# A change to a kernel

A Trainium2 kernel in raw Bass. Each change is traced through the code before it is run; then its result is given, and at the end why.

## The inputs

The reference program's inputs, by name, type and shape:

~~~text
L0_attn_a_x: float32 [2, 2048, 512]
L0_attn_a_W_rvk: float32 [1536, 512]
L0_attn_a_W_out: float32 [512, 512]
L0_attn_a_time_decay: float32 [512]
L0_attn_a_time_first: float32 [512]
L0_attn_b_in_proj_w: float32 [2048, 512]
L0_attn_b_conv_w: float32 [1024, 1, 4]
L0_attn_b_conv_b: float32 [1024]
L0_attn_b_x_proj_w: float32 [160, 1024]
L0_attn_b_dt_proj_w: float32 [1024, 128]
L0_attn_b_dt_proj_b: float32 [1024]
L0_attn_b_A_log: float32 [1024, 16]
L0_attn_b_D_param: float32 [1024]
L0_attn_b_out_proj_w: float32 [512, 1024]
L0_ffn_lut: float32 [16]
L0_ffn_gate_idx: int32 [1376, 512]
L0_ffn_up_idx: int32 [1376, 512]
L0_ffn_down_idx: int32 [512, 1376]
~~~

## The kernel

This version passes the check below. Parts that the changes do not touch are left out, as marked.

~~~python
from contextlib import ExitStack
import concourse.bass as bass
from concourse import mybir
ALU = mybir.AluOpType
ACT = mybir.ActivationFunctionType
F32 = mybir.dt.float32
I32 = mybir.dt.int32
P = 128
CH = 256
TT = CH // P
# ... lines 11 to 16 stand in the diff
F2_STAT = 1
F2_NORM = 27
F1_RES = 34
F2_EVAC = 36
F2_SILU = (41, 44, 47, 50, 53, 55)
MULT = -1
M_STAT = 56
M_NORM = 58
F2_RES = 62
def hybrid_block_kernel(
    nc, x, w_rvk, w_out, decay, first, idx, lut, w_in, conv_w, conv_b, w_x, w_dt, b_dt, a_log, d_skip, w_o, inner, out
):
    N, H = x.shape
    KH = H // P
    NC = N // CH
    SEQ = NC // 2
    E = w_in.shape[1] // 2
    ME = E // P
    S = a_log.shape[2]
    R = w_dt.shape[0]
    KC = conv_w.shape[2]
    IN = inner
    MI = -(-IN // P)
    LAST = IN - (MI - 1) * P
    GU = KH * IN
    WF = 2 * GU + MI * H
    PIECES = WF // DEC
    NP = (MI + 1) // 2
    NE = S * ME // 2
    assert WF == idx.shape[1] and WF % DEC == 0 and PIECES == 2 * NC and R == P and KC == 4
    def least(n):
        return max(n, 0) if isinstance(n, int) else n
    x_t = x.rearrange("(c t p) d -> c p t d", t=TT, p=P)
    out_t = out.rearrange("(c t p) d -> c p t d", t=TT, p=P)
    x1_d = nc.dram_tensor("x1_scratch", (N, H), F32, kind="Internal").ap().rearrange("(c t p) d -> c p t d", t=TT, p=P)
    x2_d = nc.dram_tensor("x2_scratch", (N, H), F32, kind="Internal").ap().rearrange("(c t p) d -> c p t d", t=TT, p=P)
    bc_d = nc.dram_tensor("bc_scratch", (NC, 2, S, CH), F32, kind="Internal").ap()
    with ExitStack() as ctx:
        sem = lambda name: ctx.enter_context(nc.semaphore(name))
        def buf(stack, name, shape, dt=F32):
            return stack.enter_context(nc.sbuf_tensor(name, [P] + shape, dt))
# ... lines 58 to 60 left out
        wd = wffn[:, 2 * GU:WF].rearrange("p (k n) -> p k n", k=MI)
        ident = buf(ctx, "ident", [P])
# ... lines 63 to 88 left out
        with ExitStack() as pa:
# ... lines 90 to 109 left out
            M = buf(pa, "M", [KH, CH])
# ... lines 111 to 117 left out
            trP = pa.enter_context(nc.psum_tensor("trP", [P, KH, CH], F32))
            rvkP = [pa.enter_context(nc.psum_tensor(f"rvkP{s}", [P, KH, CH], F32)) for s in range(2)]
            outP = pa.enter_context(nc.psum_tensor("outP", [P, TT, H], F32))
# ... lines 121 to 131 left out
            def _(sp):
# ... lines 133 to 141 left out
                def store_piece(c, more):
                    for h in range(2):
# ... lines 144 to 147 left out
                        if more:
# ... lines 149 to 178 left out
            def _(pool):
                nc.gpsimd.memset(ident[:], 0.0).then_inc(ident_zero, 1)
                nc.gpsimd.memset(mhalf[:], -0.5).then_inc(const_ready, 1)
                pool.wait_ge(ident_zero, 1)
                nc.gpsimd.affine_select(out=ident[:], in_=ident[:], compare_op=ALU.not_equal, fill=1.0, base=0,
# ... lines 184 to 188 left out
                def step(c, s, front, back):
# ... lines 190 to 192 left out
                    if back:
# ... lines 194 to 202 left out
                        nc.gpsimd.tensor_tensor(M[:], EK[:], vv[s][:], ALU.mult).then_inc(a_kv, 1)
                        pool.wait_ge(a_mix, c + 1)
                        pool.wait_ge(a_kv, c + 1)
                        nc.gpsimd.tensor_tensor(vv[s][:], MB[:], vv[s][:], ALU.mult).then_inc(a_bv, 1)
                        pool.wait_ge(a_pq, 2 * KH * (c + 1))
                        nc.gpsimd.tensor_tensor(Z[:], MA[:], pX[:, :, 0:CH], ALU.mult).then_inc(a_oldp, 1)
# ... lines 209 to 211 left out
                        nc.gpsimd.tensor_tensor(Z[:], Z[:], sg[s][:], ALU.mult).then_inc(a_nsig, 1)
# ... lines 213 to 215 left out
                        nc.gpsimd.tensor_tensor(MB[:], M[:], MA[:], ALU.mult).then_inc(a_nt, 1)
                        pool.wait_ge(a_rec, c + 1)
                        pool.wait_ge(a_out, c)
                        nc.gpsimd.tensor_tensor(yT[:], Z[:], MB[:], ALU.mult).then_inc(a_y, 1)
                steps_a(step, pool)
            @block.scalar
            def _(act):
                act.wait_ge(par_loaded, 80)
                nc.scalar.activation(dec[:], dec[:], ACT.Exp).then_inc(setup_step, 1)
                def step(c, s, front, back):
                    f, sf = c + 1, 1 - s
                    if front:
                        act.wait_ge(a_tr, f + 1)
                        act.wait_ge(a_rvk, 3 * f)
                        nc.scalar.activation(xnT[:], trP[:], ACT.Copy).then_inc(a_xnT, 1)
# ... lines 231 to 248 left out
                    if front:
# ... lines 250 to 252 left out
                        nc.scalar.activation(kk[sf][:], rvkP[sf][:], ACT.Copy).then_inc(a_evac, 1)
                    if back:
                        act.wait_ge(a_den, c + 1)
                        act.wait_ge(a_oldp, c + 1)
                        nc.scalar.activation(MA[:], M[:], ACT.Ln).then_inc(a_ln, 1)
                        act.wait_ge(a_ln, c + 1)
                        nc.scalar.activation(MA[:], MA[:], ACT.Exp, scale=-1.0).then_inc(a_r0, 1)
                    if front:
# ... lines 261 to 265 left out
                        nc.scalar.activation(vv[sf][:], rvkP[sf][:], ACT.Copy).then_inc(a_evac, 1)
                steps_a(step, act)
            @block.tensor
            def _(pe):
                pe.wait_ge(const_ready, 2)
                pe.wait_ge(par_loaded, 80)
                def product(c):
                    pe.wait_ge(a_y, c + 1)
                    pe.wait_ge(a_resid, c)
                    for t in range(TT):
                        for k in range(KH):
                            last = nc.tensor.matmul(outP[:, t, :], yT[:, k, t * P:(t + 1) * P], wo1[:, k, :],
                                                    start=(k == 0), stop=(k == KH - 1))
                    last.then_inc(a_out, 1)
                def step(c, s, front, back):
                    f, sf = c + 1, 1 - s
                    if front:
                        pe.wait_ge(a_xn, TT * (f + 1))
                        pe.wait_ge(a_xnT, f)
                        for k in range(KH):
                            for t in range(TT):
                                last = nc.tensor.transpose(trP[:, k, t * P:(t + 1) * P], xn[:, t, k * P:(k + 1) * P], ident[:])
                        last.then_inc(a_tr, 1)
                    if back and not (isinstance(c, int) and c == 0):
                        product(c - 1)
                    if front:
                        pe.wait_ge(a_xnT, f + 1)
                        for g, part in enumerate((2, 0, 1)):
                            pe.wait_ge(a_evac, least(3 * f + g - 1))
                            for m in range(KH):
                                for k in range(KH):
                                    last = nc.tensor.matmul(rvkP[(sf + g) % 2][:, m, :], wr[:, k, part * H + m * P:part * H + (m + 1) * P],
                                                            xnT[:, k, :], start=(k == 0), stop=(k == KH - 1))
                            last.then_inc(a_rvk, 1)
# ... lines 300 to 302 left out
            def _(dve):
# ... lines 304 to 312 left out
                V.tensor_scalar(dec[:], dec[:], -1.0, None, ALU.mult).then_inc(setup_step, 1)
                lutI = lutS[:].bitcast(I32).rearrange("p (a b) -> p a b", b=2)
                V.tensor_tensor(lutX[:], lutI[:, :, 0], lutI[:, :, 1], ALU.bitwise_xor)
                V.tensor_scalar(nfst[:], fst[:], -1.0, None, ALU.mult).then_inc(setup_step, 1)
                dve.wait_ge(setup_step, 4)
                def alone(semaphore, count):
                    dve.wait_ge(semaphore, count)
                    V.memset(tick[:], 0.0)
                def decode(c, h):
# ... lines 322 to 326 left out
                    def pick(dst, b, src, k=0):
                        if k:
                            alone(dec_step, 18 * q + k)
                        return V.copy_predicated(dst[:], bit[b][:], src[:])
# ... lines 331 to 352 left out
                def resid(c):
                    dve.wait_ge(a_out, c + 1)
                    dve.wait_ge(xr_loaded, 16 * (c + 1))
                    V.tensor_tensor(XR[:], outP[:], XR[:], ALU.add).then_inc(a_resid, 1)
# ... lines 357 to 366 left out
                def norm(g, s):
                    dve.wait_ge(a_rstd, g + 1)
                    dve.wait_ge(a_tr, g)
                    for t in range(TT):
                        V.tensor_scalar(xn[:, t, :], X[s][:, t, :], mv[:, t, 0:1], rstd[:, t:t + 1],
                                        ALU.subtract, ALU.mult).then_inc(a_xn, 1)
                def step(c, s, front, back):
# ... lines 374 to 381 left out
                    if back:
# ... lines 383 to 385 left out
                        V.tensor_scalar(oX[:, :, 0:1], oX[:, :, CH:CH + 1], keep[:, bass.ds(c, 1)], floor[:, bass.ds(c, 1)],
                                        ALU.mult, ALU.add).then_inc(a_carry, 1)
                        V.tensor_scalar(pX[:, :, 0:1], pX[:, :, CH:CH + 1], keep[:, bass.ds(c, 1)], None, ALU.mult).then_inc(a_carry, 1)
                        V.tensor_scalar(qX[:, :, 0:1], qX[:, :, CH:CH + 1], keep[:, bass.ds(c, 1)], None, ALU.mult).then_inc(a_carry, 1)
# ... lines 390 to 398 left out
                        for m in range(KH):
                            V.tensor_tensor_scan(pX[:, m, 1:CH + 1], EO[:, m, :], M[:, m, :], pX[:, m, 0:1], ALU.mult, ALU.add).then_inc(a_pq, 1)
                            V.tensor_tensor_scan(qX[:, m, 1:CH + 1], EO[:, m, :], EK[:, m, :], qX[:, m, 0:1], ALU.mult, ALU.add).then_inc(a_pq, 1)
                        dve.wait_ge(a_mix, c + 1)
                        dve.wait_ge(a_pq, 2 * KH * (c + 1))
                        V.tensor_tensor(M[:], MA[:], qX[:, :, 0:CH], ALU.mult).then_inc(a_old, 1)
                        dve.wait_ge(a_old, c + 1)
                        V.tensor_tensor(M[:], M[:], MB[:], ALU.add).then_inc(a_den, 1)
                        if not (isinstance(c, int) and c == 0):
                            resid(c - 1)
                        more = front and not (isinstance(c, int) and c == NC - 2)
                        if more:
# ... lines 411 to 413 left out
                        if more:
                            norm(c + 2, s)
                        dve.wait_ge(a_nt, c + 1)
                        V.scalar_tensor_tensor(MB[:], MB[:], 2.0, MA[:], ALU.subtract, ALU.mult, reverse0=True).then_inc(a_rec, 1)
                steps_a(step, dve)
                resid(NC - 1)
        win = buf(ctx, "win", [KH, 2 * E])
        wx = buf(ctx, "wx", [ME, R + 2 * S])
        wdt = buf(ctx, "wdt", [E])
        wo = buf(ctx, "wo", [ME, H])
        cw = buf(ctx, "cw", [ME, KC])
        cb = buf(ctx, "cb", [ME])
        bdt = buf(ctx, "bdt", [ME])
        dsk = buf(ctx, "dsk", [ME])
        A = buf(ctx, "A", [ME, S])
        XM = buf(ctx, "XM", [TT, H])
        X3 = buf(ctx, "X3", [TT, H])
        nrm = buf(ctx, "nrm", [TT, H])
        nT = buf(ctx, "nT", [KH, CH])
        hT = buf(ctx, "hT", [MI, CH])
        U = buf(ctx, "U", [ME, CH])
        delta = buf(ctx, "delta", [ME, CH])
        yacc = buf(ctx, "yacc", [ME, CH])
        sgm = buf(ctx, "sgm", [ME, CH])
        bcS = buf(ctx, "bcS", [CH])
        dtl = buf(ctx, "dtl", [CH])
        xext = [buf(ctx, f"xext{s}", [2, CH + KC - 1]) for s in range(2)]
        cc = buf(ctx, "cc", [ME, KC - 1])
        hc = buf(ctx, "hc", [S, ME])
# ... lines 443 to 445 left out
        W = [ctx.enter_context(nc.psum_tensor(f"W{s}", [P, 4, CH], F32)) for s in range(2)]
        D = ctx.enter_context(nc.psum_tensor("D", [P, ME, CH], F32))
# ... lines 448 to 453 left out
        n_tr, n_T = sem("n_tr"), sem("n_T")
        f_gu, f_silu, f_h, f_out, f_res = sem("f_gu"), sem("f_silu"), sem("f_h"), sem("f_out"), sem("f_res")
        m_x, m_ext, m_tap, m_in, m_conv, m_cc = sem("m_x"), sem("m_ext"), sem("m_tap"), sem("m_in"), sem("m_conv"), sem("m_cc")
        m_u, m_skip, m_g, m_sg, m_bc, m_bcS = sem("m_u"), sem("m_skip"), sem("m_g"), sem("m_sg"), sem("m_bc"), sem("m_bcS")
        m_dt, m_dtl, m_dp, m_abs, m_relu = sem("m_dt"), sem("m_dtl"), sem("m_dp"), sem("m_abs"), sem("m_relu")
        m_exp, m_ln, m_delta, m_du = sem("m_exp"), sem("m_ln"), sem("m_delta"), sem("m_du")
        s_dA, s_dBu, s_scan, s_hc = sem("s_dA"), sem("s_dBu"), sem("s_scan"), sem("s_hc")
        s_prod, s_hC, s_acc = sem("s_prod"), sem("s_hC"), sem("s_acc")
        m_y, m_out, m_res = sem("m_y"), sem("m_out"), sem("m_res")
        def early(i):
            return ("F1", 1) if isinstance(i, int) and i == 0 else ("F1", i + 2)
        def late(i):
            return ("F1", 2) if isinstance(i, int) and i == 0 else ("F2", i - 1)
        norms, ffns, loads = [("F1", 0), ("M", 0)], [("F1", 0)], [("x1", 0)]
        for i in range(NC):
            norms += [early(i)] * (i + 2 < NC) + [late(i)] + [("M", i + 1)] * (i + 1 < NC)
            ffns += [early(i)] * (i + 2 < NC) + [late(i)]
            loads += [("x1", i + 2)] * (i + 2 < NC) + [("x2", i + 1)] * (0 < i < NC - 1)
        norms, ffns = norms + [("F2", NC - 1)], ffns + [("F2", NC - 1)]
        def number(order, kind, chunk):
            if isinstance(chunk, int):
                return order.index((kind, chunk))
            lo = {"F1": 3, "F2": 0, "M": 2, "x1": 3, "x2": 2}[kind]
            at = [order.index((kind, n)) for n in range(lo, lo + NC - 3)]
            step = at[1] - at[0]
            assert at == list(range(at[0], at[-1] + 1, step))
            return chunk * step + (at[0] - lo * step)
        norm_no = lambda kind, chunk: number(norms, kind, chunk)
        ffn_no = lambda kind, chunk: number(ffns, kind, chunk)
        load_no = lambda kind, chunk: number(loads, kind, chunk)
        def steps_b(step, eng):
            step(0, False, True, True)
            with eng.Fori(1, NC - 2) as i:
                step(i, True, True, True)
            step(NC - 2, True, False, True)
            step(NC - 1, True, False, False)
        def places(f1):
            if f1:
# ... lines 492 to 497 stand in the diff
            @block.sync
            def _(sp):
                sp.dma_start(XM[:], x1_d[0]).then_inc(xm_loaded, 16)
                for t, d in ((A, a_log), (cw, conv_w), (cb, conv_b), (bdt, b_dt), (dsk, d_skip)):
                    sp.dma_start(t[:], d).then_inc(small_loaded, 16)
                sp.dma_start(X3[:], x1_d[1]).then_inc(x3_loaded, 16)
                sp.dma_start(win[:], w_in.rearrange("(k p) n -> p k n", p=P)).then_inc(wts_loaded, 16)
                sp.dma_start(wx[:], w_x.rearrange("(k p) n -> p k n", p=P)).then_inc(wts_loaded, 16)
                sp.dma_start(wdt[:], w_dt).then_inc(wts_loaded, 16)
                sp.dma_start(wo[:], w_o.rearrange("(k p) n -> p k n", p=P)).then_inc(wts_loaded, 16)
                def keep_x2(i, rows_):
                    sp.wait_ge(f_res, ffn_no("F1", i) + 1)
                    sp.wait_ge(small_loaded, 80)
                    sp.dma_start(x2_d[i], rows_[:]).then_inc(x2_stored, 16)
                def load_x2(i, stored):
                    sp.wait_ge(x2_stored, 16 * stored)
                    sp.wait_ge(small_loaded, 80)
                    sp.dma_start(XM[:], x2_d[i]).then_inc(xm_loaded, 16)
                def step(i, back, f1, more):
                    if f1:
                        sp.wait_ge(n_done, TT * (norm_no("M", i) + 1))
                        sp.wait_ge(small_loaded, 80)
                        sp.dma_start(XM[:], x1_d[i + 2]).then_inc(xm_loaded, 16)
                    elif more:
                        sp.wait_ge(n_done, TT * (norm_no("M", i) + 1))
                        load_x2(i + 1, NC)
                    sp.wait_ge(m_bcS, i + 1)
                    sp.wait_ge(small_loaded, 80)
                    sp.dma_start(bc_d[i].rearrange("a n t -> (a n) t"), bcS[0:2 * S, :]).then_inc(bc_stored, 16)
                    sp.wait_ge(bc_stored, 16 * (i + 1))
                    sp.wait_ge(small_loaded, 80)
                    for n in range(S):
# ... lines 530 to 533 left out
                        if n == 10 and f1:
                            if back:
                                keep_x2(i + 2, XM)
                            else:
                                keep_x2(1, X3)
                        if n == 12 and f1 and back:
                            load_x2(i + 1, i + 3)
                    if not back:
                        keep_x2(2, XM)
                        sp.wait_ge(n_done, TT * (norm_no("M", 1) + 1))
                        sp.wait_ge(x2_stored, 16 * 3)
                    if back:
                        sp.wait_ge(f_res, ffn_no("F2", i - 1) + 1)
                        sp.wait_ge(small_loaded, 80)
                        sp.dma_start(out_t[i - 1], X3[:]).then_inc(out_stored, 16)
                        sp.wait_ge(out_stored, 16 * i)
                        sp.wait_ge(small_loaded, 80)
                    sp.dma_start(X3[:], x2_d[i]).then_inc(x3_loaded, 16)
                keep_x2(0, XM)
                sp.wait_ge(x2_stored, 16)
                steps_b(step, sp)
                sp.wait_ge(f_res, ffn_no("F2", NC - 1) + 1)
                sp.dma_start(out_t[NC - 1], X3[:]).then_inc(out_stored, 16)
                sp.wait_ge(out_stored, 16 * NC)
            @block.gpsimd
            def _(pool):
                def root(L):
                    pool.wait_ge(n_veps, L + 1)
                    pool.wait_ge(n_done, TT * L)
                    nc.gpsimd.tensor_tensor(rstd[:], veps[:], mhalf[:], ALU.pow).then_inc(n_rstd, 1)
                def step(i, back, f1, more):
                    at = places(f1)
                    if f1:
                        root(norm_no(*early(i)))
                    def outer(e):
                        n, j = divmod(e, 4)
                        slot = n % 3
                        if j == 0:
                            pool.wait_ge(bc_loaded[slot], 16 * ((6 if slot == 0 else 5) * i + n // 3 + 1))
                        if e < 4:
                            pool.wait_ge(m_du, 4 * i + e + 1)
                        else:
                            pool.wait_ge(s_scan, 2 * NE * i + 2 * (e - 3))
                        nc.gpsimd.tensor_tensor(dBu[e % 4][:], U[:, 2 * j:2 * j + 2, :], BC[slot][:, 0:1, :].to_broadcast([P, 2, CH]),
                                                ALU.mult).then_inc(s_dBu, 1)
                    def add(e):
                        n, j = divmod(e, 4)
                        r = 3 * n + j
                        pool.wait_ge(s_prod, NE * i + e + 1)
                        if r == 0:
                            pool.wait_ge(m_skip, ME * (i + 1))
                        if r >= 3:
                            pool.wait_ge(s_acc, 3 * S * i + r - 2)
                        y = yacc[:, 2 * j:2 * j + 2, :]
                        nc.gpsimd.tensor_tensor(y, y, prod[r % 2][:], ALU.add).then_inc(s_acc, 1)
                    for e in range(4):
                        outer(e)
                    for e in range(NE):
                        if e + 4 < NE:
                            outer(e + 4)
                        if e % 4 < 3:
                            add(e)
                        if e == F2_STAT:
                            root(norm_no(*late(i)))
                        if more and e == at["m_stat"]:
                            root(norm_no("M", i + 1))
                for L in range(2):
                    root(L)
                steps_b(step, pool)
                root(norm_no("F2", NC - 1))
# ... lines 604 to 613 stand in the diff
                    else:
# ... lines 615 to 628 stand in the diff
                        for h in range(2):
                            m = 2 * q + h
                            N_.activation(U[:, m, :], src[:, a + h, :], ACT.Identity, bias=cb[:, m:m + 1],
                                          scale=cw[:, m, KC - 1:KC]).then_inc(m_tap, 1)
                    for q in range(ME // 2):
# ... lines 634 to 643 stand in the diff
                    for m in range(ME):
                        N_.activation(yacc[:, m, :], U[:, m, :], ACT.Identity, scale=dsk[:, m:m + 1]).then_inc(m_skip, 1)
                    act.wait_ge(s_scan, 2 * NE * i)
                    at = places(f1)
                    for k in range(ME // 2 + 2):
                        if k < 4:
                            act.wait_ge(m_dp, 4 * i + k + 1)
                            for h in range(2):
                                m = 2 * k + h
                                N_.activation(dBu[k][:, h, :], D[:, m, :], ACT.Abs, bias=bdt[:, m:m + 1]).then_inc(m_abs, 1)
                        if 1 <= k < 5:
                            act.wait_ge(m_abs, ME * i + 2 * k)
                            N_.activation(dBu[k - 1][:], dBu[k - 1][:], ACT.Exp, scale=-1.0).then_inc(m_exp, 1)
                        if k >= 2:
                            act.wait_ge(m_exp, 4 * i + k - 1)
                            N_.activation(dBu[k - 2][:], dBu[k - 2][:], ACT.Ln, bias=1.0).then_inc(m_ln, 1)
                    for e in range(NE):
                        n, j = divmod(e, 4)
                        if e >= 4:
                            act.wait_ge(s_prod, NE * i + e - 3)
                        else:
                            act.wait_ge(m_delta, 4 * i + e + 1)
                        for m in (2 * j, 2 * j + 1):
                            N_.activation(D[:, m, :], delta[:, m, :], ACT.Exp, scale=A[:, m, n:n + 1]).then_inc(s_dA, 1)
                        for h in range(2):
# ... lines 669 to 697 stand in the diff
                def chain(dst, terms):
# ... lines 699 to 750 stand in the diff
                        project(i - 1, 0)
# ... lines 752 to 762 stand in the diff
                    for m in range(ME):
                        last = chain(D[:, m, :], [(wdt[:, m * P:(m + 1) * P], dtl[:])])
                        if m % 2:
                            last.then_inc(m_dp, 1)
                    if back:
                        project(i - 1, 1)
                    pe.wait_ge(m_bcS, i + 1)
                    for h in range(2):
# ... lines 771 to 794 stand in the diff
                def alone(semaphore, count):
                    dve.wait_ge(semaphore, count)
                    V.memset(tick[:], 0.0)
                def stats(L, rows_):
                    dve.wait_ge(n_done, TT * L)
                    for t in range(TT):
                        V.bn_stats(bnst[:, t, :], rows_[:, t, :]).then_inc(n_stat, 1)
                    alone(n_stat, TT * (L + 1))
                    for t in range(TT):
                        V.bn_aggr(mv[:, t, :], bnst[:, t, :]).then_inc(n_var, 1)
                    dve.wait_ge(n_var, TT * (L + 1))
                    V.tensor_scalar(veps[:], mv[:, :, 1], EPS, None, ALU.add).then_inc(n_veps, 1)
                def norm(L, rows_):
                    dve.wait_ge(n_rstd, L + 1)
# ... lines 809 to 825 stand in the diff
                    dve.wait_ge(s_prod, NE * (i + 1))
                    dve.wait_ge(m_sg, 2 * (i + 1))
                    for h in range(2):
                        g = sgm[:, 4 * h:4 * h + 4, :]
# ... lines 830 to 836 stand in the diff
                    dve.wait_ge(m_conv, 24 * i + 6 * max(q - 1, 0))
                    dve.wait_ge(m_cc, 4 * i + max(q - 1, 0))
                    V.tensor_copy(x_[:, :, 0:KC - 1], cq).then_inc(m_in, 1)
                    dve.wait_ge(m_tap, ME * i + 2 * q + 2)
                    dve.wait_ge(m_in, 4 * i + q + 1)
                    for k in range(KC - 1):
                        for h in range(2):
                            m = 2 * q + h
                            if k:
                                dve.wait_ge(m_conv, 24 * i + 6 * q + 2 * (k - 1) + h + 1)
                            V.scalar_tensor_tensor(U[:, m, :], x_[:, h, k:k + CH], cw[:, m, k:k + 1], U[:, m, :],
                                                   ALU.mult, ALU.add).then_inc(m_conv, 1)
                    V.tensor_scalar(cq, x_[:, :, CH:CH + KC - 1], keep[:, bass.ds(i + 1, 1)], None, ALU.mult).then_inc(m_cc, 1)
                def step(i, back, f1, more):
                    at = places(f1)
                    for q in range(ME // 2):
                        conv(i, q)
                    if f1:
                        if back:
                            dve.wait_ge(xm_loaded, 16 * (load_no("x1", i + 2) + 1))
                        else:
                            dve.wait_ge(x3_loaded, 16)
                        early_rows = XM if back else X3
                        stats(norm_no(*early(i)), early_rows)
                        dve.wait_ge(n_tr, norm_no("M", i) + 1)
                        norm(norm_no(*early(i)), early_rows)
                    dve.wait_ge(s_dA, 2 * NE * i)
                    for m in range(ME):
                        dve.wait_ge(m_abs, ME * i + m + 2 - m % 2)
                        V.tensor_scalar(delta[:, m, :], D[:, m, :], bdt[:, m:m + 1], 0.0, ALU.add, ALU.max).then_inc(m_relu, 1)
                    for j in range(ME // 2):
                        pair = slice(2 * j, 2 * j + 2)
                        dve.wait_ge(m_ln, 4 * i + j + 1)
                        dve.wait_ge(m_relu, ME * i + 2 * (j + 1))
                        V.tensor_tensor(delta[:, pair, :], delta[:, pair, :], dBu[j][:], ALU.add).then_inc(m_delta, 1)
                        dve.wait_ge(m_skip, ME * (i + 1))
                        dve.wait_ge(m_bc, i + 1)
                        dve.wait_ge(m_delta, 4 * i + j + 1)
                        V.tensor_tensor(U[:, pair, :], U[:, pair, :], delta[:, pair, :], ALU.mult).then_inc(m_du, 1)
                    if back:
                        out_resid(i - 1)
                    def scan(e, m):
# ... lines 879 to 882 left out
                        V.tensor_tensor_scan(D[:, m, :], D[:, m, :], dBu[e % 4][:, m % 2, :], hc[:, n, m:m + 1],
                                             ALU.mult, ALU.add).then_inc(s_scan, 1)
                    def save(e):
                        n, j = divmod(e, 4)
                        dve.wait_ge(s_scan, 2 * NE * i + 2 * e + 2)
                        V.tensor_scalar(hc[:, n, 2 * j:2 * j + 2], D[:, 2 * j:2 * j + 2, CH - 1], keep[:, bass.ds(i + 1, 1)], None,
                                        ALU.mult).then_inc(s_hc, 1)
                    def times_c(e):
# ... lines 891 to 894 left out
                        if j < 3:
                            dve.wait_ge(s_acc, 3 * S * i + max(r - 1, 0))
                            V.tensor_tensor(prod[r % 2][:], h_, c_, ALU.mult).then_inc(s_prod, 1)
                        else:
                            dve.wait_ge(s_hc, NE * i + e + 1)
                            V.tensor_tensor(h_, h_, c_, ALU.mult).then_inc(s_hC, 1)
                    def add(e):
                        dve.wait_ge(m_skip, ME * (i + 1))
                        dve.wait_ge(s_prod, NE * i + e - 3)
                        dve.wait_ge(s_hC, S * i + e // 4 + 1)
                        V.tensor_tensor(yacc[:, 6:8, :], D[:, 6:8, :], yacc[:, 6:8, :], ALU.add).then_inc(s_prod, 1)
                    for e in range(NE + 4):
                        j = e % 4
                        if e < NE:
                            scan(e, 2 * j)
                        if 1 <= e <= NE:
                            save(e - 1)
                        if e < NE:
                            scan(e, 2 * j + 1)
                        if 2 <= e <= NE + 1 and (e - 2) % 4 == 3:
                            add(e - 2)
                        if 1 <= e <= NE:
                            times_c(e - 1)
                        if e == NE + 1:
                            gate_y(i)
                        late_rows = X3 if back else XM
                        if e == F2_STAT:
                            if back:
                                dve.wait_ge(m_res, i)
                            else:
                                dve.wait_ge(xm_loaded, 16 * (load_no("x1", 2) + 1))
                            stats(norm_no(*late(i)), late_rows)
                        if e == at["norm"]:
                            if f1:
                                dve.wait_ge(f_h, NP * (ffn_no(*early(i)) + 1))
                            else:
                                dve.wait_ge(n_tr, norm_no("M", i) + 1)
# ... lines 932 to 944 stand in the diff
                            else:
                                dve.wait_ge(f_res, ffn_no(*early(i)) + 1)
                            stats(norm_no("M", i + 1), XM if back else X3)
                        if more and e == at["m_norm"]:
                            dve.wait_ge(f_h, NP * (ffn_no(*late(i)) + 1))
                            norm(norm_no("M", i + 1), XM if back else X3)
                V.memset(hc[:], 0.0)
                V.memset(cc[:], 0.0).then_inc(b_setup, 1)
                dve.wait_ge(b_setup, 2)
                V.tensor_scalar(A[:], A[:], -1.0, None, ALU.mult).then_inc(b_setup, 1)
                dve.wait_ge(xm_loaded, 16)
# ... lines 956 to 963 stand in the diff
                norm(1, XM)
                steps_b(step, dve)
                out_resid(NC - 1)
                L, F = norm_no("F2", NC - 1), ffn_no("F2", NC - 1)
                dve.wait_ge(m_res, NC)
                dve.wait_ge(f_h, NP * F)
# ... lines 970 to 977 stand in the diff
    import concourse.bacc as bacc
    from concourse.bass_utils import run_bass_kernel_spmd
    ffn, mamba, rwkv = "L0_ffn_", "L0_attn_b_", "L0_attn_a_"
    x = np.asarray(a[rwkv + "x"])
    B, T, H = x.shape
    def columns(v):
        v = np.asarray(v)
        return np.moveaxis(v.reshape((-1, P) + v.shape[1:]), 0, 1)
    gate, up, down = (np.asarray(a[ffn + n]) for n in ("gate_idx", "up_idx", "down_idx"))
    inner = gate.shape[0]
    tiles = -(-inner // P)
    down = np.pad(down.T, ((0, tiles * P - inner), (0, 0)))
    idx = np.concatenate([columns(w).reshape(P, -1) for w in (gate.T, up.T, down)], axis=1)
    arrays = dict(
        x=x.reshape(B * T, H),
        w_rvk=np.asarray(a[rwkv + "W_rvk"]).T,
        w_out=np.asarray(a[rwkv + "W_out"]).T,
        decay=columns(a[rwkv + "time_decay"]),
        first=columns(a[rwkv + "time_first"]),
        idx=idx,
        lut=np.asarray(a[ffn + "lut"]),
        w_in=np.asarray(a[mamba + "in_proj_w"]).T,
        conv_w=columns(np.asarray(a[mamba + "conv_w"])[:, 0]),
        conv_b=columns(a[mamba + "conv_b"]),
        w_x=np.asarray(a[mamba + "x_proj_w"]).T,
        w_dt=np.asarray(a[mamba + "dt_proj_w"]).T,
        b_dt=columns(a[mamba + "dt_proj_b"]),
        a_log=columns(a[mamba + "A_log"]),
        d_skip=columns(a[mamba + "D_param"]),
        w_o=np.asarray(a[mamba + "out_proj_w"]).T,
    )
    arrays = {n: np.ascontiguousarray(v) for n, v in arrays.items()}
    nc = bacc.Bacc("TRN2", target_bir_lowering=False, num_devices=1)
    args = {n: nc.dram_tensor(n, v.shape, mybir.dt.from_np(v.dtype), kind="ExternalInput").ap() for n, v in arrays.items()}
    out = nc.dram_tensor("out", (B * T, H), F32, kind="ExternalOutput").ap()
# ... lines 1013 to 1015 left out
~~~

## The check

Each version is built for the chip and then run in the instruction-level simulator with its race detector on. The run must end, and the outputs must be finite and agree with the reference within bounds. A version can fail by a data race, a semaphore race, a deadlock, NaN or inf, wrong values, a read of memory that it has not written, or a refusal by the build. The simulator fills memory that was never written with NaN and refuses most reads of bytes that still belong to an earlier tile.

## Change 1, to the kernel above

~~~diff
--- before.py
+++ after.py
@@ -11,6 +11,7 @@
 EPS = 1e-5
 FLOOR = -1e38
 DEC = 520
+TURN_AT = 6
 G_SILU = (5, 8)
 F1_EVAC = 9
 F1_SILU = (13, 16, 19, 22, 25, 27)
@@ -492,6 +493,9 @@
                 return dict(norm=F2_NORM, evac=F2_EVAC, silu=F2_SILU, res=F2_RES, m_stat=M_STAT, m_norm=M_NORM, m_evac=NE)
             return dict(norm=F2_STAT + 1, evac=F1_EVAC + 2, silu=[e + 3 for e in F1_SILU], res=F1_RES + 3,
                         m_stat=F1_RES - 6, m_norm=F1_RES - 4, m_evac=F1_RES + 7)
+        SIDE_0, SIDE_EARLY, SIDE_LAST = 0, 1, 1
+        def side_late(f1):
+            return 1 - SIDE_EARLY if f1 else SIDE_EARLY
         def rows(p):
             return [(m, LAST if m == MI - 1 else P) for m in (2 * p, 2 * p + 1) if m < MI]
         with nc.Block() as block:
@@ -604,10 +608,10 @@
             @block.scalar
             def _(act):
                 N_ = nc.scalar
-                def evac(L):
+                def evac(L, side):
                     act.wait_ge(n_tr, L + 1)
-                    N_.activation(nT[:], W[0][:], ACT.Copy).then_inc(n_T, 1)
-                def silu(F, L, p):
+                    N_.activation(nT[:], W[side][:], ACT.Copy).then_inc(n_T, 1)
+                def silu(F, L, p, side):
                     act.wait_ge(f_gu, NP * F + p + 1)
                     if p < 2:
                         act.wait_ge(n_tr, L + 1)
@@ -615,14 +619,14 @@
                         act.wait_ge(f_h, NP * F + p - 1)
                     r = rows(p)
                     w = len(r) * CH
-                    N_.activation(nrm[0:r[0][1], p % 2, 0:w], W[1 - p % 2][0:r[0][1], 0:len(r), :].rearrange("p a t -> p (a t)"),
+                    N_.activation(nrm[0:r[0][1], p % 2, 0:w], W[(side + p) % 2][0:r[0][1], 0:len(r), :].rearrange("p a t -> p (a t)"),
                                   ACT.Silu).then_inc(f_silu, 1)
                 def step(i, back, f1, more):
                     for q in range(ME // 2):
                         act.wait_ge(m_x, 2 * i + q // 2 + 1)
                         act.wait_ge(m_cc, 4 * i + max(q - 1, 0))
                         act.wait_ge(m_conv, 24 * i + 6 * max(q - 1, 0))
-                        src = W[1 - q // 2]
+                        src = W[q // 2]
                         a = 2 * (q % 2)
                         N_.activation(xext[q % 2][:, :, KC - 1:], src[:, a:a + 2, :], ACT.Copy).then_inc(m_ext, 1)
                         act.wait_ge(s_dBu, NE * i)
@@ -634,10 +638,10 @@
                         act.wait_ge(m_conv, 24 * i + 6 * (q + 1))
                         N_.activation(U[:, 2 * q:2 * q + 2, :], U[:, 2 * q:2 * q + 2, :], ACT.Silu).then_inc(m_u, 1)
                     act.wait_ge(m_dt, i + 1)
-                    N_.activation(dtl[:], W[0][:, 0, :], ACT.Copy).then_inc(m_dtl, 1)
+                    N_.activation(dtl[:], W[1][:, 0, :], ACT.Copy).then_inc(m_dtl, 1)
                     act.wait_ge(m_bc, i + 1)
                     act.wait_ge(bc_stored, 16 * i)
-                    N_.activation(bcS[0:2 * S, :], W[0][0:2 * S, 2, :], ACT.Copy).then_inc(m_bcS, 1)
+                    N_.activation(bcS[0:2 * S, :], W[1][0:2 * S, 2, :], ACT.Copy).then_inc(m_bcS, 1)
                     N_.preload_act_table_set("natural_log_exp_and_others")
                     act.wait_ge(m_u, 4 * (i + 1))
                     act.wait_ge(m_y, 2 * i)
@@ -669,29 +673,29 @@
                             if e == G_SILU[h]:
                                 act.wait_ge(m_g, 2 * i + h + 1)
                                 act.wait_ge(m_out, TT * i)
-                                N_.activation(sgm[:, 4 * h:4 * h + 4, :], W[h][:], ACT.Silu).then_inc(m_sg, 1)
+                                N_.activation(sgm[:, 4 * h:4 * h + 4, :], W[1 - h][:], ACT.Silu).then_inc(m_sg, 1)
                         if f1 and e == F1_EVAC:
-                            evac(norm_no(*early(i)))
+                            evac(norm_no(*early(i)), SIDE_EARLY)
                         if e == at["evac"]:
-                            evac(norm_no(*late(i)))
+                            evac(norm_no(*late(i)), side_late(f1))
                         for p in range(NP):
                             if f1 and e == F1_SILU[p]:
-                                silu(ffn_no(*early(i)), norm_no(*early(i)), p)
+                                silu(ffn_no(*early(i)), norm_no(*early(i)), p, SIDE_EARLY)
                             if e == at["silu"][p]:
-                                silu(ffn_no(*late(i)), norm_no(*late(i)), p)
+                                silu(ffn_no(*late(i)), norm_no(*late(i)), p, side_late(f1))
                         if more and e == min(at["m_evac"], NE - 1):
-                            evac(norm_no("M", i + 1))
+                            evac(norm_no("M", i + 1), 1 - side_late(f1))
                 act.wait_ge(small_loaded, 80)
                 N_.activation(A[:], A[:], ACT.Exp).then_inc(b_setup, 1)
-                evac(0)
+                evac(0, SIDE_0)
                 for p in range(NP):
-                    silu(0, 0, p)
-                evac(1)
+                    silu(0, 0, p, SIDE_0)
+                evac(1, 1 - SIDE_0)
                 act.wait_ge(b_setup, 3)
                 steps_b(step, act)
-                evac(norm_no("F2", NC - 1))
+                evac(norm_no("F2", NC - 1), SIDE_LAST)
                 for p in range(NP):
-                    silu(ffn_no("F2", NC - 1), norm_no("F2", NC - 1), p)
+                    silu(ffn_no("F2", NC - 1), norm_no("F2", NC - 1), p, SIDE_LAST)
             @block.tensor
             def _(pe):
                 T_ = nc.tensor
@@ -699,52 +703,51 @@
                     for n, (lhsT, rhs) in enumerate(terms):
                         last = T_.matmul(dst, lhsT, rhs, start=(n == 0), stop=(n == len(terms) - 1))
                     return last
-                def turn(L):
+                def turn(L, side):
                     pe.wait_ge(n_done, TT * (L + 1))
                     for k in range(KH):
                         for t in range(TT):
-                            last = T_.transpose(W[0][:, k, t * P:(t + 1) * P], nrm[:, t, k * P:(k + 1) * P], ident[:])
+                            last = T_.transpose(W[side][:, k, t * P:(t + 1) * P], nrm[:, t, k * P:(k + 1) * P], ident[:])
                     last.then_inc(n_tr, 1)
-                def ffn(F, L):
+                def ffn(F, L, side, free, then=None):
                     for p in range(NP):
-                        Wp = W[1 - p % 2]
-                        if p < 2:
+                        Wp = W[(side + p) % 2]
+                        if p == 0:
                             pe.wait_ge(n_T, L + 1)
-                        else:
+                        elif p == 1 and free:
+                            pe.wait_ge(*free)
+                        elif p > 1:
                             pe.wait_ge(f_h, NP * F + p - 1)
                         for half, wt in ((0, wg), (2, wu)):
                             for m, r in rows(p):
                                 last = chain(Wp[0:r, half + m % 2, :], [(wt[:, k, m * P:m * P + r], nT[:, k, :]) for k in range(KH)])
                         last.then_inc(f_gu, 1)
                     pe.wait_ge(f_h, NP * F + NP - 1)
-                    o = W[1][:].rearrange("p (t a) n -> p t (a n)", t=TT)
-                    for t in range(TT):
-                        for k in range(MI - 1):
-                            T_.matmul(o[:, t, :], hT[:, k, t * P:(t + 1) * P], wd[:, k, :], start=(k == 0), stop=False)
+                    o = W[side][:].rearrange("p (t a) n -> p t (a n)", t=TT)
+                    def down(t, k):
+                        r = LAST if k == MI - 1 else P
+                        return T_.matmul(o[:, t, :], hT[0:r, k, t * P:(t + 1) * P], wd[0:r, k, :], start=(k == 0), stop=(k == MI - 1))
+                    for k in range(MI - 1):
+                        down(0, k)
                     pe.wait_ge(f_h, NP * F + NP)
-                    for t in range(TT):
-                        last = T_.matmul(o[:, t, :], hT[0:LAST, MI - 1, t * P:(t + 1) * P], wd[0:LAST, MI - 1, :], start=False, stop=True)
+                    down(0, MI - 1)
+                    for k in range(MI):
+                        if k == TURN_AT and then is not None:
+                            turn(then, 1 - side)
+                        last = down(1, k)
                     last.then_inc(f_out, 1)
                 def project(i, t):
                     pe.wait_ge(m_y, 2 * (i + 1))
-                    chain(W[1][:].rearrange("p (t a) n -> p t (a n)", t=TT)[:, t, :],
+                    chain(W[0][:].rearrange("p (t a) n -> p t (a n)", t=TT)[:, t, :],
                           [(sgm[:, k, t * P:(t + 1) * P], wo[:, k, :]) for k in range(ME)]).then_inc(m_out, 1)
-                def first_product(i, free0, free1):
-                    pe.wait_ge(*free0)
-                    turn(norm_no("M", i))
-                    pe.wait_ge(*free1)
+                def first_product(i, free, h_free):
                     pe.wait_ge(n_T, norm_no("M", i) + 1)
                     for h in range(2):
+                        if h == h_free:
+                            pe.wait_ge(*free)
                         for m in range(4 * h, 4 * h + 4):
-                            last = chain(W[1 - h][:, m % 4, :], [(win[:, k, m * P:(m + 1) * P], nT[:, k, :]) for k in range(KH)])
+                            last = chain(W[h][:, m % 4, :], [(win[:, k, m * P:(m + 1) * P], nT[:, k, :]) for k in range(KH)])
                         last.then_inc(m_x, 1)
-                def whole_ffn(kind, i, free0, free1):
-                    F, L = ffn_no(kind, i), norm_no(kind, i)
-                    pe.wait_ge(*free0)
-                    turn(L)
-                    pe.wait_ge(*free1)
-                    ffn(F, L)
-                    return (f_h, NP * (F + 1)), (f_res, F + 1)
                 def step(i, back, f1, more):
                     if back:
                         pe.wait_ge(m_tap, ME * i + 4)
@@ -752,11 +755,11 @@
                     for q in range(ME // 2):
                         pe.wait_ge(m_u, 4 * i + q + 1)
                         for k in (2 * q, 2 * q + 1):
-                            dt = T_.matmul(W[0][:, 0, :], wx[:, k, 0:R], U[:, k, :], start=(k == 0), stop=(k == ME - 1))
+                            dt = T_.matmul(W[1][:, 0, :], wx[:, k, 0:R], U[:, k, :], start=(k == 0), stop=(k == ME - 1))
                         if q == ME // 2 - 1:
                             dt.then_inc(m_dt, 1)
                         for k in (2 * q, 2 * q + 1):
-                            bc = T_.matmul(W[0][0:2 * S, 2, :], wx[:, k, R:R + 2 * S], U[:, k, :], start=(k == 0), stop=(k == ME - 1))
+                            bc = T_.matmul(W[1][0:2 * S, 2, :], wx[:, k, R:R + 2 * S], U[:, k, :], start=(k == 0), stop=(k == ME - 1))
                     bc.then_inc(m_bc, 1)
                     pe.wait_ge(s_prod, NE * i)
                     pe.wait_ge(m_dtl, i + 1)
@@ -771,24 +774,33 @@
                         if h == 1:
                             pe.wait_ge(m_res, i)
                         for m in range(4 * h, 4 * h + 4):
-                            last = chain(W[h][:, m % 4, :], [(win[:, k, E + m * P:E + (m + 1) * P], nT[:, k, :]) for k in range(KH)])
+                            last = chain(W[1 - h][:, m % 4, :], [(win[:, k, E + m * P:E + (m + 1) * P], nT[:, k, :]) for k in range(KH)])
                         last.then_inc(m_g, 1)
-                    free = (m_sg, 2 * i + 1), (m_sg, 2 * i + 2)
+                    mamba = norm_no("M", i + 1) if more else None
+                    F, L = ffn_no(*late(i)), norm_no(*late(i))
+                    pe.wait_ge(m_sg, 2 * i + 1)
                     if f1:
-                        free = whole_ffn(*early(i), *free)
-                    free = whole_ffn(*late(i), *free)
+                        E_, L_ = ffn_no(*early(i)), norm_no(*early(i))
+                        turn(L_, SIDE_EARLY)
+                        ffn(E_, L_, SIDE_EARLY, (m_sg, 2 * i + 2), L)
+                        ffn(F, L, 1 - SIDE_EARLY, (f_res, E_ + 1), mamba)
+                    else:
+                        turn(L, SIDE_EARLY)
+                        ffn(F, L, SIDE_EARLY, (m_sg, 2 * i + 2), mamba)
                     if more:
-                        first_product(i + 1, *free)
-                turn(0)
-                ffn(0, 0)
+                        first_product(i + 1, (f_res, F + 1), side_late(f1))
+                turn(0, SIDE_0)
+                ffn(0, 0, SIDE_0, None, 1)
                 pe.wait_ge(wts_loaded, 64)
-                first_product(0, (f_h, NP), (f_res, 1))
+                first_product(0, (f_res, 1), SIDE_0)
                 steps_b(step, pe)
                 F = ffn_no("F2", NC - 2)
-                pe.wait_ge(f_res, F + 1)
+                pe.wait_ge(f_h, NP * (F + 1))
                 for t in range(TT):
                     project(NC - 1, t)
-                whole_ffn("F2", NC - 1, (f_h, NP * (F + 1)), (m_res, NC))
+                pe.wait_ge(f_res, F + 1)
+                turn(norm_no("F2", NC - 1), SIDE_LAST)
+                ffn(F + 1, norm_no("F2", NC - 1), SIDE_LAST, (m_res, NC))
             @block.vector
             def _(dve):
                 V = nc.vector
@@ -809,17 +821,17 @@
                     for t in range(TT):
                         V.tensor_scalar(nrm[:, t, :], rows_[:, t, :], mv[:, t, 0:1], rstd[:, t:t + 1],
                                         ALU.subtract, ALU.mult).then_inc(n_done, 1)
-                def gated(F, p):
+                def gated(F, p, side):
                     dve.wait_ge(f_silu, NP * F + p + 1)
                     if p == 0:
                         dve.wait_ge(f_out, F)
                     r = rows(p)
                     n, w = r[0][1], len(r)
                     V.tensor_tensor(hT[0:n, 2 * p:2 * p + w, :], nrm[0:n, p % 2, 0:w * CH].rearrange("p (a t) -> p a t", a=w),
-                                    W[1 - p % 2][0:n, 2:2 + w, :], ALU.mult).then_inc(f_h, 1)
-                def resid(ready, count, rows_, done):
+                                    W[(side + p) % 2][0:n, 2:2 + w, :], ALU.mult).then_inc(f_h, 1)
+                def resid(ready, count, rows_, done, side):
                     dve.wait_ge(ready, count)
-                    V.tensor_tensor(rows_[:].rearrange("p t d -> p (t d)"), W[1][:].rearrange("p a n -> p (a n)"),
+                    V.tensor_tensor(rows_[:].rearrange("p t d -> p (t d)"), W[side][:].rearrange("p a n -> p (a n)"),
                                     rows_[:].rearrange("p t d -> p (t d)"), ALU.add).then_inc(done, 1)
                 def gate_y(i):
                     dve.wait_ge(s_acc, 3 * S * (i + 1))
@@ -830,7 +842,7 @@
                         V.tensor_tensor(g, yacc[:, 4 * h:4 * h + 4, :], g, ALU.mult).then_inc(m_y, 1)
                 def out_resid(i):
                     dve.wait_ge(x3_loaded, 16 * (i + 2))
-                    resid(m_out, TT * (i + 1), X3, m_res)
+                    resid(m_out, TT * (i + 1), X3, m_res, 0)
                 def conv(i, q):
                     x_ = xext[q % 2]
                     cq = cc[:, 2 * q:2 * q + 2, :]
@@ -932,13 +944,13 @@
                             norm(norm_no(*late(i)), late_rows)
                         for p in range(NP):
                             if f1 and e == F1_SILU[p] + MULT:
-                                gated(ffn_no(*early(i)), p)
+                                gated(ffn_no(*early(i)), p, SIDE_EARLY)
                             if e == at["silu"][p] + MULT:
-                                gated(ffn_no(*late(i)), p)
+                                gated(ffn_no(*late(i)), p, side_late(f1))
                         if f1 and e == F1_RES:
-                            resid(f_out, ffn_no(*early(i)) + 1, early_rows, f_res)
+                            resid(f_out, ffn_no(*early(i)) + 1, early_rows, f_res, SIDE_EARLY)
                         if e == at["res"]:
-                            resid(f_out, ffn_no(*late(i)) + 1, late_rows, f_res)
+                            resid(f_out, ffn_no(*late(i)) + 1, late_rows, f_res, side_late(f1))
                         if more and e == at["m_stat"]:
                             if back:
                                 dve.wait_ge(xm_loaded, 16 * (load_no("x2", i + 1) + 1))
@@ -956,8 +968,8 @@
                 stats(0, XM)
                 norm(0, XM)
                 for p in range(NP):
-                    gated(0, p)
-                resid(f_out, 1, XM, f_res)
+                    gated(0, p, SIDE_0)
+                resid(f_out, 1, XM, f_res, SIDE_0)
                 dve.wait_ge(f_h, NP)
                 dve.wait_ge(f_res, 1)
                 stats(1, XM)
@@ -970,8 +982,8 @@
                 stats(L, X3)
                 norm(L, X3)
                 for p in range(NP):
-                    gated(F, p)
-                resid(f_out, F + 1, X3, f_res)
+                    gated(F, p, SIDE_LAST)
+                resid(f_out, F + 1, X3, f_res, SIDE_LAST)
     return nc
 def kernel(**a):
     import numpy as np
~~~

### Trace

1. The diff in order.
- `TURN_AT = 6` is new, and so are `SIDE_0 = 0`, `SIDE_EARLY = SIDE_LAST = 1` and `side_late(f1)` (0 with f1, otherwise 1).
- Scalar: `evac` and `silu` take a side. x moves to `W[q // 2]`, dt and B/C to `W[1]`, the gates to `W[1 - h]`.
- Tensor: `turn` and `ffn` take sides. `ffn` gets `free` and `then`, runs its down product t by t, and issues `turn(then, 1 - side)` inside t=1. `project` writes `W[0]`, and `first_product` loses its turn. `whole_ffn` is removed, together with its waits.
- Step, prologue and tail of the tensor queue are rewritten.
- Vector: `gated` and `resid` take sides, with `out_resid` on side 0.

2. Sizes. The Scalar and Vector steps of phase B index `at["silu"][p]` with six entries, so NP is at most 6. `WF = 8*IN + MI*H` must be a multiple of 520. With H = 512 (KH = 4, since nT shares the [4, CH] shape of W) and MI = 11, IN = 1376 gives 11008 + 5632 = 16640 = 32*520, so NC = 16, LAST = 96, NP = 6. Each W is 4*256*4 = 4096 bytes, two banks; D is 8192 bytes, four banks. The eight banks are used as before, and no tensor grows.

3. Within one `ffn`, is a side reused too soon? p = 0, 2, 4 use `W[side]`, p = 1, 3, 5 use the other. For p > 1, `f_h >= NP*F + p - 1` means piece p-2 was multiplied out, and `gated` itself waited for `f_silu` of that piece, so both readers are done. p = 0 overwrites the transposes after `n_T >= L + 1`. The down product in `W[side]` waits for `NP*F + 5`, which covers p = 4. These are closed by those waits.

4. The down product: t = 0 fills `o[:, 0, :]`, the first bank of the side (512 fp32), t = 1 the second. Each group starts with start at k = 0 in its own bank, so neither clears the other's written bits. The turn in the middle of t = 1 writes the other side, in other banks, so the open group keeps its bits. Piece 5 left that other side before `f_h >= NP*F + NP`, waited before `down(0, MI - 1)`. The memory is sound.

5. The new ordering is the question: `turn(then, 1 - side)` stands before `last.then_inc(f_out, 1)`, and `turn` begins with `pe.wait_ge(n_done, TT * (L + 1))`. Can the norm L = then be completed before this ffn's f_out? That must hold for every caller.

6. Caller one, step with f1, early ffn, then = late norm. On the Vector queue `gated` early p = 5 runs at e = F1_SILU[5] + MULT = 26, the late norm at e = 27 after `f_h >= NP*(early+1)`, and the early resid at e = 34. The norm comes seven trips before the wait on f_out. The late rows (X3 with back) were taken by the stats at e = 1, independent of the early ffn. No cycle here.

7. Caller two, step with f1, late ffn, then = M of chunk i+1. `gated` late p = 5 is at 54, stats M at 56, norm M at 58, late resid at 62. Stats at 56 need `xm_loaded` of x2 for i+1 (back), or `f_res` of the early ffn (i = 0). The x2 load waits on x2_stored, whose newest store is `keep_x2(i + 2, XM)` waiting on the early f_res, produced at e = 34. That precedes the late ffn's f_out. The pool root for M sits at e = 56 too. This closes.

8. Caller three, step NC-2 without f1: silu entries become 16, 19, 22, 25, 28, 30. `gated` p = 5 is at 29, m_stat at 28, m_norm at 30, res at 37. The norm again precedes the resid. At NC-1, `more` is false and then is None.

9. Caller four, the prologue: `turn(0, SIDE_0)` and then `ffn(0, 0, SIDE_0, None, 1)`. `norms = [("F1", 0), ("M", 0)]`, so L = 1 is the Mamba norm of chunk 0, whose rows are the output of this very ffn. The Vector queue reads:
`stats(0, XM)`, `norm(0, XM)`, six `gated(0, p, SIDE_0)`, `resid(f_out, 1, XM, f_res, SIDE_0)`, `dve.wait_ge(f_h, NP)`, `dve.wait_ge(f_res, 1)`, `stats(1, XM)`, `norm(1, XM)`.

10. With numbers. After `norm(0, XM)`, n_done = 2. The tensor queue does turn 0 (n_tr = 1), pieces 0 to 5 (f_gu = 6), and sees f_h reach 5, then 6. It runs t = 0 in full, then t = 1 for k = 0 to 5. At k = 6, `then is not None` holds and `turn(1, 1)` waits for n_done >= 2*(1+1) = 4. f_out is still 0, since its increment is attached to `down(1, 10)`, behind that wait on the same queue. The Vector queue sits in `resid` at `dve.wait_ge(f_out, 1)`. Only `norm` increments n_done, and `norm(1, XM)` stands after that resid.

11. Could another party break the circle? The pool's `root(1)` waits for n_veps >= 2, which comes from `stats(1, XM)`, also behind the resid. The Scalar queue has finished its six silus and stands at `evac(1, 1)`, waiting for n_tr >= 2. Sync waits in `keep_x2(0, XM)` for f_res >= 1. Nothing else increments f_out, and the queue cannot move matmuls past a sequencer wait: the Trainium skill (TensorE page) lets only LDWEIGHTS be pulled ahead, with MATMULs in program order. The circle is closed.

12. Is anything met earlier? In the prologue, p = 1 runs with `free` None into `W[1]`, which no instruction of this block touched before; the readers of p = 0 sit on `W[0]`. `silu` p = 0 and 1 write nrm only after `n_tr >= 1`. `down(t, k)` restricts k = 10 to 96 partitions in both operands, and `gated` wrote hT there with n = 96. No race appears on the way to the stall.

13. The remaining places, briefly. In steps, dt and B/C go to `W[1]` and are copied before the gates; the allocation order of those waits is partly left out, but it lies after the stall. In the tail, `project` into `W[0]` follows `f_h >= NP*(F+1)`, while the last down product of that ffn is in `W[1]`, and the final turn follows `f_res >= F+1`. Neither is reached.

14. Weighing. The prologue cycle depends on no timing: the tensor queue needs n_done = 4 before giving f_out = 1, and the Vector queue needs f_out = 1 before giving n_done = 4. Steady-state callers are fine because their next norm uses other rows. The forecast is a deadlock in the first phase B ffn.

Verdict before the run: it deadlocks (chance of passing: 3 in 100).

### Result

The version deadlocked.

~~~text
DeadlockException: Deadlock detected!
simulate(): machine quiescent with 42 timeline(s) still parked — deadlock:
  core 0 I-2117: parked on SemWait { wait: SyncWait { sync_type: semaphore, id: 169, ant_name: Some("f_res"), wait_mode: sem_ge_imm, wait_value: Some(1), wait_reg: None }, receive_overhead_ns: 0 }
  core 0 I-2503: parked on SemWait { wait: SyncWait { sync_type: semaphore, id: 160, ant_name: Some("n_veps"), wait_mode: sem_ge_imm, wait_value: Some(2), wait_reg: None }, receive_overhead_ns: 8 }
  core 0 I-4113: parked on SemWait { wait: SyncWait { sync_type: semaphore, id: 163, ant_name: Some("n_tr"), wait_mode: sem_ge_imm, wait_value: Some(2), wait_reg: None }, receive_overhead_ns: 8 }
  core 0 I-5726: parked on SemWait { wait: SyncWait { sync_type: semaphore, id: 162, ant_name: Some("n_done"), wait_mode: sem_ge_imm, wait_value: Some(4), wait_reg: None }, receive_overhead_ns: 29 }
[cut]
~~~

## Trying a fix

Steps 9 to 11 found it: I-5726 waits for n_done 4 in the prologue's nested turn, I-2503 for n_veps 2, I-4113 for n_tr 2, I-2117 for f_res 1; the message is cut before the Vector wait. Only this caller normalises its own output, so its turn must follow f_out.

~~~diff
--- before.py
+++ after.py
@@ -791,5 +791,6 @@
                         first_product(i + 1, (f_res, F + 1), side_late(f1))
                 turn(0, SIDE_0)
-                ffn(0, 0, SIDE_0, None, 1)
+                ffn(0, 0, SIDE_0, None)
+                turn(1, 1 - SIDE_0)
                 pe.wait_ge(wts_loaded, 64)
                 first_product(0, (f_res, 1), SIDE_0)
~~~

f_out now reaches 1 before the tensor queue waits for n_done 4, so resid, stats and norm can run. The turn still writes W[1], whose last reader ended by f_h 6, and evac(1, 1) empties it before first_product writes h=1. W[0] is guarded by f_res 1. The step callers keep their nested turn, since their norms precede the resid. The remaining risk is a side reused too early in a step or the tail, partly left out; the printed waits appear to cover it. Chance of passing: 90 in 100.

The patched version passed the check.

The run confirms that f_out may precede the Mamba turn and that the step callers complete with their turn nested; the patched version was not run on a chip. The patch cures the fault. It gives up the nested turn in the prologue only, where no turn can stand ahead of the f_out it depends on. The printed code shows no other caller to mend.

## Why change 1 failed

The rule comes from the code: a wait placed ahead of an increment on one queue deadlocks when the instruction that would satisfy it stands, on another queue, behind a wait for that increment. Before the change the turn stood in `first_product`, called after `ffn(0, 0)` had issued its f_out increment. A chip would hang too (not run), since the Trainium skill's TensorE page lets only LDWEIGHTS move ahead and keeps MATMULs in program order.

The trace in hindsight. The forecast was right, and by the true cause. Steps 9, 10 and 11 decided it, and they hold. Step 2's IN = 1376 follows from the printed inputs (`L0_ffn_gate_idx`: [1376, 512]); the cycle does not depend on it. Step 13 left the order of some step waits open because lines are left out. The patched version keeps the step callers of steps 6 to 8 unchanged, so its pass settles that their embedded turns complete in the simulator, and that the tail of step 13 does too.

To carry over. When a wait is moved ahead of an increment on the same queue, check every caller, the prologue included: what satisfies that wait must not itself depend on the increment now behind it.
